# A change to a kernel

A Trainium2 kernel in raw Bass. Each change is traced through the code before it is run; then its result is given, and at the end why.

## The inputs

From the reference program:

~~~python
kernel_name = 'mk_decoder_preln_d2_seqx_r4_00a3cb'
~~~

The reference program's inputs, by name, type and shape:

~~~text
x: float32 [4, 512, 256]
ctx_1024: float32 [4, 1024, 256]
L0_attn_Wq: float32 [256, 256]
L0_attn_bq: float32 [256]
L0_attn_Wk: float32 [256, 256]
L0_attn_bk: float32 [256]
L0_attn_Wv: float32 [256, 256]
L0_attn_bv: float32 [256]
L0_xattn_gamma_media: float32 [256]
L0_xattn_beta_media: float32 [256]
L0_xattn_gamma_lat: float32 [256]
L0_xattn_beta_lat: float32 [256]
L0_xattn_Wq: float32 [256, 1024]
L0_xattn_bq: float32 [1024]
L0_xattn_Wkv: float32 [256, 2048]
L0_xattn_bkv: float32 [2048]
L0_xattn_Wo: float32 [1024, 256]
L0_xattn_bo: float32 [256]
L0_ffn_w1: float32 [1024, 256]
L0_ffn_conv_w: float32 [1024, 1, 3]
L0_ffn_conv_b: float32 [1024]
L0_ffn_w2: float32 [256, 1024]
L1_attn_Wq: float32 [256, 256]
L1_attn_bq: float32 [256]
L1_attn_Wk: float32 [256, 256]
L1_attn_bk: float32 [256]
L1_attn_Wv: float32 [256, 256]
L1_attn_bv: float32 [256]
L1_attn_Wo: float32 [256, 256]
L1_attn_bo: float32 [256]
L1_xattn_Wq: float32 [256, 256]
L1_xattn_bq: float32 [256]
L1_xattn_Wk: float32 [256, 256]
L1_xattn_bk: float32 [256]
L1_xattn_Wv: float32 [256, 256]
L1_xattn_bv: float32 [256]
L1_xattn_Wo: float32 [256, 256]
L1_xattn_bo: float32 [256]
L1_ffn_Wg: float32 [256, 8]
L1_ffn_bg: float32 [8]
L1_ffn_W1: float32 [8, 256, 256]
L1_ffn_b1: float32 [8, 256]
L1_ffn_W2: float32 [8, 256, 256]
L1_ffn_b2: float32 [8, 256]
~~~

## The kernel

This version passes the check below. Parts that the changes do not touch are left out, as marked.

~~~python
import concourse.bass as bass
import numpy as np
from concourse import mybir
from contextlib import ExitStack
F32 = mybir.dt.float32
F16 = mybir.dt.float16
BF16 = mybir.dt.bfloat16
ALU = mybir.AluOpType
ACT = mybir.ActivationFunctionType
AX = mybir.AxisListType
B, S, D = 4, 512, 256
NCTX = 1024
P = 128
NT = S // P
DC = D // P
# ... lines 16 to 21 left out
LH, LD = 16, 16
HR = 48
SR = HR + 2
# ... lines 25 to 27 left out
NE = 8
# ... lines 29 to 39 left out
NW = _n
WCH = 8
assert NW % WCH == 0
WC = NW // WCH
# ... lines 44 to 60 left out
        self.sem = ctx.enter_context(nc.semaphore(name))
# ... lines 62 to 64 left out
class Order:
    def __init__(self, eng, sem):
        self.eng, self.sem, self.n, self.base, self.open = eng, sem, 0, 0, []
# ... lines 68 to 70 left out
    def wait(self, lag=0):
        self.eng.wait_ge(self.sem, self.base + self.n - lag)
    def link(self, ins):
        self.mark(ins)
        self.wait()
# ... lines 76 to 82 left out
def decoder(nc, x_dram, ctx_dram, ctxT_dram, w_dram, moe_in, tern_in, col_in, row_in, b2_in, mask_in,
            rope_q_in, rope_k_in, ident_in, ident16_in, out):
    c_ = ExitStack()
    with c_:
# ... lines 87 to 90 left out
        wh, wl = sb("wh", [P, NW], F16), sb("wl", [P, NW], F16)
# ... lines 92 to 99 left out
        b2 = sb("b2", [NE, D])
        b2h, b2l = sb("b2h", [NE, D], F16), sb("b2l", [NE, D], F16)
# ... lines 102 to 104 left out
        ident = sb("ident", [P, P])
        ident16 = sb("ident16", [P, P], F16)
# ... lines 107 to 124 left out
        sel = sb("sel", [P, 4, 4, P], F16)
        k_pad = sb("k_pad", [P, 1])
# ... lines 127 to 147 left out
        stage = lay.take([WCH, WC])
# ... lines 149 to 198 left out
        VW = LD + 1
# ... lines 200 to 221 left out
        const_in, mask_in_s, mask_set, table_in, pads_set = (sig("const_in"), sig("mask_in"), sig("mask_set"), sig("table_in"),
                                                          sig("pads_set"))
        w_in = [sig(f"w_in{i}") for i in range(WCH)]
        w_hi, w_lo, b2_hi = sig("w_hi"), sig("w_lo"), sig("b2_hi")
        t_in, t_sum, t_all, t_done = sig("t_in"), sig("t_sum"), sig("t_all"), sig("t_done")
# ... lines 227 to 230 left out
        sel_set = sig("sel_set")
# ... lines 232 to 271 left out
        def W(name, c, n0, n):
            width = next(w_ for k_, _, w_ in RESIDENT if k_ == name)
            at = OFF[name] + c * width + n0
            return wh[:, bass.ds(at, n)], wl[:, bass.ds(at, n)]
# ... lines 276 to 289 left out
        CTX_DST = [both(cT, slice(None), slice(None), slice(512 * k, 512 * k + 512)) for k in range(3)]
# ... lines 291 to 324 left out
        SELF_SELECT, SELF_VALUE = (2, 4, 6, 7, 8, 9, 10), (3, 5, 11, 12)
        CROSS_SELECT, CROSS_VALUE = (3, 7, 11, 12, 14, 15, 16), (1, 2, 5, 6, 9, 10, 18, 19)
        MODES = [Mode(0, 1, 0, 0, 0), Mode(1, 2, 39, 40, 64)]
        assert [m.n_slots for m in MODES] == [39, 71]
        block = c_.enter_context(nc.Block())
        @block.sync
        def _(sp):
            def load_context(t):
                sp.dma_start(ctx_tok, ctx_dram[bass.ds(t, 1)].rearrange("b (i p) d -> p (b i) d", p=P)).then_inc(c_in.sem, 16)
            sp.sem_inc(x_out.sem, 1)
            for k in range(2):
                sp.dma_start(tstage[k], tern_in[k]).then_inc(t_in.sem, 16)
            for k in range(WCH):
                if k == 2:
                    for dst, src in [(col, col_in), (row, row_in), (b2, b2_in), (ident, ident_in), (ident16, ident16_in)]:
                        sp.dma_start(dst[:], src).then_inc(const_in.sem, 16)
                if k == 4:
                    load_context(0)
                if k == 5:
                    sp.dma_start(mask_raw, mask_in).then_inc(mask_in_s.sem, 16)
                sp.dma_start(stage[:, k, :], w_dram[:, WC * k:WC * k + WC]).then_inc(w_in[k].sem, 16)
            for dst, src in [(rope_q, rope_q_in), (rope_k, rope_k_in)]:
                sp.dma_start(dst[:], src).then_inc(table_in.sem, 16)
            sp.wait_ge(w_lo.sem, WCH)
            sp.wait_ge(t_done.sem, 2)
            def transpose_hi(b, n, s_, later):
                sp.wait_ge(s_hi.sem, s_hi.at(b, n + 1))
                alone(sp)
                if later:
                    sp.wait_ge(o_mm.sem, o_mm.at(b, n - 1))
                    alone(sp)
                sp.dma_start_transpose(xpT[s_][0], xq[s_][0]).then_inc(th_in[s_].sem, 16)
            def transpose_lo(b, n, s_):
                sp.wait_ge(s_lo.sem, s_lo.at(b, n + 1))
                alone(sp)
                sp.dma_start_transpose(xpT[s_][1], xq[s_][1]).then_inc(tl_in[s_].sem, 16)
            with sp.Fori(0, B) as b:
                sp.wait_ge(x_out.sem, x_out.at(b, 0))
                alone(sp)
                sp.dma_start(x[:], x_dram[bass.ds(b, 1)].rearrange("b (i p) d -> p (b i) d", p=P)).then_inc(x_in.sem, 16)
                for n in range(2):
                    transpose_hi(b, n, n, False)
                    transpose_lo(b, n, n)
                with sp.Fori(0, NTI // 2 - 1) as it:
                    for s_ in range(2):
                        transpose_hi(b, 2 * it + 2 + s_, s_, True)
                        transpose_lo(b, 2 * it + 2 + s_, s_)
                sp.wait_ge(xo_added.sem, xo_added.at(b, 2))
                alone(sp)
                sp.dma_start(craw, ctxT_dram[bass.ds(b, 1)].rearrange("b (c p) t -> p (b c) t", p=P)).then_inc(craw_in.sem, 16)
                def shift_rows(mode, g_):
                    sp.wait_ge(sl_free.sem, sl_free.at(b, mode.slot0 + mode.z_shift[g_] + 1))
                    alone(sp)
                    for e in range(2):
                        for part in range(2):
                            r0 = 64 * e + HR + part
                            sp.dma_start(qs[r0:r0 + 1, 2 * g_:2 * g_ + 2, :], sh[8 * e:8 * e + 8, g_ % 2, part, :])\
# ... lines 382 to 385 left out
                for done, n in ((lv_mm, 6), (k_st, LH), (q_st, LH)):
                    sp.wait_ge(done.sem, done.at(b, n))
                    alone(sp)
                sp.dma_start(arena[:, HE:HE * 2 * NE], moe_in[:, 0:HE * (2 * NE - 1)]).then_inc(raw_in.sem, 16)
                sp.dma_start(raw_last, moe_in[:, HE * (2 * NE - 1):HE * 2 * NE]).then_inc(raw_in.sem, 16)
                for g_ in range(1, GROUPS):
                    if g_ == GROUPS - 1:
                        sp.wait_ge(b_mm.sem, b_mm.at(b, MODES[1].tile0 + MODES[1].tiles // 2))
                        alone(sp)
                        load_context((b + 1) % B)
                    shift_rows(MODES[1], g_)
                sp.wait_ge(e_added.sem, e_added.at(b, NE))
                alone(sp)
                sp.dma_start(out[bass.ds(b, 1)].rearrange("b (i p) d -> p (b i) d", p=P), x[:]).then_inc(x_out.sem, 16)
            sp.wait_ge(x_out.sem, x_out.at(B, 0))
        @block.gpsimd
        def _(pool):
            nc.gpsimd.memset(ones, 1.0).then_inc(pads_set.sem, 1)
            for t in (*y_pad, *akT_pad):
                nc.gpsimd.memset(t[:, :, 0:BL], 0.0).then_inc(pads_set.sem, 1)
                nc.gpsimd.memset(t[:, :, BL + S:], 0.0).then_inc(pads_set.sem, 1)
            nc.gpsimd.memset(sel[:], 0.0).then_inc(pads_set.sem, 1)
            pool.wait_ge(const_in.sem, 16 * 5)
            pool.wait_ge(mask_in_s.sem, 16)
            nc.gpsimd.tensor_copy(mask[:], mask_raw).then_inc(mask_set.sem, 1)
            def add_rotated(b, j):
                pool.wait_ge(rp_mul.sem, rp_mul.at(b, j + 1))
                nc.gpsimd.tensor_tensor(rt[:, j % 2, 0, :], rt[:, j % 2, 0, :], rt[:, j % 2, 1, :], ALU.add)\
                  .then_inc(rp_sum.sem, 1)
            def split_context(b):
# ... lines 416 to 421 left out
                for c in range(DC):
                    pool.wait_ge(cr_hi.sem, cr_hi.at(b, c + 1))
                    alone(pool)
                    nc.gpsimd.tensor_tensor(crT[1][:, c, :], craw[:, c, :], crT[0][:, c, :], ALU.subtract).then_inc(cr_lo.sem, 1)
            def split_experts(b):
                pool.wait_ge(raw_in.sem, raw_in.at(b, 32))
                alone(pool)
                for k in range(2 * NE):
                    if k:
                        pool.wait_ge(ew_lo.sem, ew_lo.at(b, k))
                        alone(pool)
                    nc.gpsimd.tensor_copy(ew[:, k, 0, :], raw[k]).then_inc(ew_hi.sem, 1)
                    pool.wait_ge(ew_hi.sem, ew_hi.at(b, k + 1))
                    nc.gpsimd.tensor_tensor(ew[:, k, 1, :], raw[k], ew[:, k, 0, :], ALU.subtract).then_inc(ew_lo.sem, 1)
            def next_rows(t):
                pool.dma_start(y[:], x_dram[bass.ds(t, 1)].rearrange("b (i p) d -> p (b i) d", p=P)).then_inc(y_in.sem, 16)
            def context_rstd(t):
                pool.wait_ge(c_var.sem, c_var.at(t, 1))
                for k in range(2):
                    nc.gpsimd.tensor_tensor(c_rstd[:, NT * k:NT * k + NT], c_ve[:, NT * k:NT * k + NT],
                                            col[:, COL["half"]:COL["half"] + NT], ALU.pow).then_inc(c_rs.sem, 1)
            def next_rstd(t):
                pool.wait_ge(n_var.sem, n_var.at(t, 1))
# ... lines 445 to 450 stand in the diff
                for k in range(6):
                    if k == 4:
                        add_rotated(b, 0)
                    pool.wait_ge(var_ready.sem, var_ready.at(b, k + 1))
                    nc.gpsimd.tensor_tensor(rstd[:], ve[:], col[:, COL["half"]:COL["half"] + NT], ALU.pow)\
                      .then_inc(rstd_ready.sem, 1)
                    if k == 3:
                        split_context(b)
                    if k == 4:
                        for j in range(1, 4):
                            add_rotated(b, j)
                        split_experts(b)
                        context_rstd(b + 1)
                pool.wait_ge(y_t.sem, y_t.at(b, 14))
                alone(pool)
                next_rows((b + 1) % B)
                next_rstd(b + 1)
        @block.tensor
        def _(pe):
            mm = nc.tensor.matmul
# ... lines 471 to 486 left out
            def keep_warm(n, bank):
                for _ in range(n):
                    mm(ps[:, bank, :], ident16[:], wh[:, 0:512], start=True, stop=True)
            def transpose_y(b, k, at=(0, 1)):
                for i in range(NT):
                    pe.wait_ge(y_ready.sem, y_ready.at(b, Y_FIRST[k] + i + 1))
                    for c in range(DC):
                        last = nc.tensor.transpose(ps[:, at[c], P * i:P * i + P], y[:, i, P * c:P * c + P], ident[:])
                        if i == NT - 1:
                            last.then_inc(y_t.sem, 1)
            def transpose_context(t):
                for half in range(2):
                    for i in range(NT):
                        pe.wait_ge(c_ready.sem, c_ready.at(t, NT * half + i + 1))
                        for c in range(DC):
                            last = nc.tensor.transpose(ps[:, 4 + 2 * half + c, P * i:P * i + P],
                                                       ctx_tok[:, NT * half + i, P * c:P * c + P], ident[:])
                            if i == NT - 1:
                                last.then_inc(c_t.sem, 1)
            def transpose_next(t):
                pe.wait_ge(c_aff.sem, c_aff.at(t, 4))
                for i in range(NT):
                    pe.wait_ge(n_ready.sem, n_ready.at(t, i + 1))
                    for c in range(DC):
                        last = nc.tensor.transpose(ps[:, 6 + c, P * i:P * i + P], y[:, i, P * c:P * c + P], ident[:])
                        if i == NT - 1:
                            last.then_inc(n_t.sem, 1)
            def transpose_chunk(c, bank):
                for i in range(NT):
                    last = nc.tensor.transpose(ps[:, bank, P * i:P * i + P], y[:, i, P * c:P * c + P], ident[:])
                last.then_inc(y_t.sem, 1)
# ... lines 518 to 529 stand in the diff
                        pe.wait_ge(e_added.sem, e_added.at(b, 0))
                    pairs = [(W(name, c, P * m, P), both(yT, slice(None), c)) for c in range(DC)]
                    last = product(ps[:, 2 + j, :], pairs) if j else first_product(b, 0, ps[:, 2, :], pairs, False, n_hi, n_lo)
                    last.then_inc(a_proj.sem, 1)
                for j in range(NT + 1):
                    last = product(ps[:, (6, 6, 7, 7, 0)[j], D * (j % 2):D * (j % 2) + D],
                                   [(both(y_pad, slice(None), c, slice(P * j, P * j + P)), W("av", c, 0, D))
                                    for c in range(DC)])
                    if j % 2 or j == NT:
                        last.then_inc(a_proj.sem, 1)
                pe.wait_ge(a_lo.sem, a_lo.at(b, 4))
                for p_ in range(4):
                    last = product(ps[:, 1 + p_ // 2, 256 * (p_ % 2):256 * (p_ % 2) + 256],
                                   [(both(aqT, slice(None), c, slice(P * p_, P * p_ + P)),
                                     both(akT_pad, slice(None), c, slice(P * p_, P * p_ + 2 * P))) for c in range(DC)])
                last.then_inc(a_scores.sem, 1)
                pe.wait_ge(a_lo.sem, a_lo.at(b, 7))
                pe.wait_ge(c_lo.sem, c_lo.at(b, 4))
                for n in range(2):
                    unit(b, 0, 0, FIRST[n], None, FIRST_BANK[n])
                keep_warm(4, 6)
                pe.wait_ge(a_exp.sem, a_exp.at(b, 1))
                for n in range(8):
                    last = nc.tensor.transpose(ps[:, 3 + n // 4, P * (n % 4):P * (n % 4) + P],
                                               a_p[:, n // 2, P * (n % 2):P * (n % 2) + P], ident[:])
# ... lines 555 to 557 left out
                for p_ in range(4):
                    last = product(ps[:, 5 + p_ // 2, 256 * (p_ % 2):256 * (p_ % 2) + 256],
                                   [(both(a_pT, slice(None), 2 * p_ + kc), both(av, slice(None), p_ + kc))
# ... lines 561 to 563 left out
            def unit(b, h, par, k, free, bank=7):
                if free is not None:
                    pe.wait_ge(u_lo.sem, u_lo.at(b, free))
                if k < 3:
                    last = product(ps[:, bank, :], [(W("xkv", c, h * XD, XD), both(cT, slice(None), c, slice(512 * k, 512 * k + 512)))
                                                 for c in range(DC)])
                elif k == 3:
                    last = product(ps[:, bank, :], [(W("xq", c, h * XD, XD), both(cT, slice(None), c, slice(NCTX, NKV)))
                                                 for c in range(DC)])
                else:
                    for t in range(4):
                        a0 = P * (4 * (k - 4) + t)
                        last = product(ps[:, bank, P * t:P * t + P],
                                       [(both(cT, slice(None), c, slice(a0, a0 + P)), W("xkv", c, h * XD + XIN, XD))
                                        for c in range(DC)])
                last.then_inc(u_mm.sem, 1)
            def scores(b, par, i, n=None):
                if n is not None:
                    pe.wait_ge(s_exp.sem, s_exp.at(b, n - 1))
                for t in range(3):
                    last = product(ps[:, 3 * (i % 2) + t, :], [(both(qT[par], slice(None), slice(P * i, P * i + P)),
                                                                both(kT[par], slice(None), slice(512 * t, 512 * t + 512)))])
                last.then_inc(s_mm.sem, 1)
            def project(h, tiles):
                for i in tiles:
                    (oh, ol), (wh_, wl_) = both(oT, slice(None), h, slice(P * i, P * i + P)), W("xo", h, 0, D)
# ... lines 590 to 638 left out
            def latent(b):
# ... lines 640 to 642 left out
                unit_sums = [(W("xkv", c, 0, XD), both(cT, slice(None), c, slice(NCTX, NKV))) for c in (1, 0)]
# ... lines 644 to 663 left out
            def bitnet(b):
# ... lines 665 to 667 left out
                def early_transposes(m):
                    pe.wait_ge(h_silu.sem, h_silu.at(b, m + 1))
                    for i in range(2):
                        last = nc.tensor.transpose(ps[:, 4 + 2 * i + m // 4, P * (m % 4):P * (m % 4) + P],
                                                   g[:, m, P * i:P * i + P], ident[:])
# ... lines 673 to 689 left out
                for i in range(2, NT):
                    pe.wait_ge(g_scaled.sem, g_scaled.at(b, i - 1))
                    for m in range(NM):
                        last = nc.tensor.transpose(ps[:, 4 + 2 * (i % 2) + m // 4, P * (m % 4):P * (m % 4) + P],
                                                   g[:, m, P * i:P * i + P], ident[:])
                    last.then_inc(g_t.sem, 1)
                for j in range(NT + 1):
                    if j < NT:
# ... lines 698 to 700 left out
                        dst = ps[:, j % 2, :].bitcast(F16)
                        for m in range(NM):
                            last = nc.tensor.transpose(dst[:, P * m:P * m + P], gi[:, j % 2, P * m:P * m + P], ident16[:])
# ... lines 704 to 713 left out
            def score_slot(b, mode, a):
# ... lines 715 to 722 left out
                for e in range(2):
                    rows = slice(64 * e, 64 * e + 64)
                    mm(ps[:, 2 * (z % 2) + e, :], qs[rows, 2 * g_ + pp, P * i:P * i + P],
                       ks[rows, 2 * g_ + pp, 512 * ch:512 * ch + 512], start=True, stop=True).then_inc(sl_mm.sem, 1)
            def shift_slot(b, mode, g_):
# ... lines 728 to 732 left out
                mm(ps[0:16, 2 * (z % 2), 0:P], nmx[:, g_ % 2, 0].rearrange("p e c i -> p (e c i)"), ident[:],
# ... lines 734 to 741 left out
            def turned_scores(b, mode, t, j):
# ... lines 743 to 752 left out
                rows = slice(64 * e, 64 * e + 64)
                mm(ps[:, 4 + n % 3, :], ks[rows, 2 * g_ + pp, P * kt:P * kt + P], qs[rows, 2 * g_ + pp, :],
                   start=True, stop=True).then_inc(b_mm.sem, 1)
            def weigh(b, mode, t, half):
# ... lines 757 to 763 left out
                cols = slice(S // 2 * half, S // 2 * half + S // 2)
# ... lines 765 to 768 left out
            def output_slot(b, mode, g_):
# ... lines 770 to 772 left out
                for i in range(NT):
                    last = nc.tensor.transpose(ps[:, 2 * (z % 2), P * i:P * i + P], o32[:, g_ % 2, P * i:P * i + P], ident[:])
                last.then_inc(sl_mm.sem, 2)
            def self_product(b, j):
                name, m = ("sk", "sq")[j % 2], j // 2
                pairs = [(W(name, c, P * m, P), both(yT, slice(None), c)) for c in range(DC)]
                last = product(ps[:, 4 + j, :], pairs) if j else first_product(b, 2, ps[:, 4, :], pairs, False)
                last.then_inc(lq_mm.sem, 1)
            def self_value(b, i):
                if i == 0:
                    pe.wait_ge(lq_lo.sem, lq_lo.at(b, 2 * DC))
                last = product(ps[:, 6 + i // 2, D * (i % 2):D * (i % 2) + D],
                               [(both(yT, slice(None), c, slice(P * i, P * i + P)), W("sv", c, 0, D)) for c in range(DC)])
                if i % 2:
                    last.then_inc(lv_mm.sem, 1)
            def cross_value(b, i):
                if i % 2 == 0 and i:
                    pe.wait_ge(lv_hi.sem, lv_hi.at(b, 2 + i // 2))
                last = product(ps[:, 7, D * (i % 2):D * (i % 2) + D],
                               [(both(crT, slice(None), c, slice(P * i, P * i + P)), W("cv", c, 0, D)) for c in range(DC)])
                if i % 2:
                    last.then_inc(lv_mm.sem, 1)
            def select(d_, src, kinds, p_, t0):
                c, jj = divmod(p_, 4)
                for part in range(2):
                    last = mm(d_, sel[:, kinds + part, jj, :], src[part][:, c, t0:t0 + 512], start=(part == 0), stop=(part == 1))
# ... lines 799 to 833 left out
            def attend(b, m_):
# ... lines 835 to 861 left out
                for i in range(NT):
                    d_, pairs = ps[:, TILE_BANK[i], 0:D], [(both(yT, slice(None), c, slice(P * i, P * i + P)),
# ... lines 864 to 877 left out
            def rope_product(b, j):
# ... lines 879 to 882 left out
                src = [both(yT, slice(None), c) if j >= 4 else both(crT, slice(None), c, slice(t0, t0 + 512)) for c in range(DC)]
                for s_, name in enumerate((("cq", "cqs") if j >= 4 else ("ck", "cks"))):
                    d_, pairs = ps[:, 4 + 2 * (j % 2) + s_, :], [(W(name, c, P * m, P), src[c]) for c in range(DC)]
# ... lines 886 to 897 left out
            def expert_hidden(b, e, par):
                for m in range(DC):
                    last = product(ps[:, 2 * par + m, :],
                                   [(tuple(ewc[:, bass.ds(2 * e * EW + HE * part + D * c + P * m, P)] for part in range(2)),
                                     both(zT, slice(None), c)) for c in range(DC)])
                    last.then_inc(e_h.sem, 1)
            def expert_out(b, e, par):
                pe.wait_ge(e_split.sem, e_split.at(b, e + 1))
                pe.wait_ge(e_added.sem, e_added.at(b, e))
                for i in range(NT):
                    last = product(ps[:, 4 + i // 2, D * (i % 2):D * (i % 2) + D],
                                   [(both(hgT[par], slice(None), c, slice(P * i, P * i + P)),
# ... lines 910 to 912 left out
            def routed(b):
# ... lines 914 to 918 left out
                for i in range(NT):
                    d_, pairs = ps[:, 2, NE * i:NE * i + NE], [(both(zT, slice(None), c, slice(P * i, P * i + P)),
# ... lines 921 to 927 left out
                for i in range(NT):
                    last = mm(ps[0:NE, 3, P * i:P * i + P], oh[:, i, 0:NE], ident16[:], start=True, stop=True)
# ... lines 930 to 932 left out
                for i in range(NT):
                    d_ = ps[:, 4 + i // 2, D * (i % 2):D * (i % 2) + D]
                    mm(d_, mT[0:NE, P * i:P * i + P], b2h[:], start=True, stop=False)
                    last = mm(d_, mT[0:NE, P * i:P * i + P], b2l[:], start=False, stop=True)
# ... lines 937 to 949 left out
                routed(b)
        @block.scalar
        def _(act):
            A = nc.scalar.activation
            for k in range(WCH):
                act.wait_ge(w_in[k].sem, 16)
                A(wh[:, WC * k:WC * k + WC], stage[:, k, :], ACT.Copy).then_inc(w_hi.sem, 1)
            act.wait_ge(const_in.sem, 16 * 5)
            A(b2h[:], b2[:], ACT.Copy).then_inc(b2_hi.sem, 1)
            def load_table(slot, func):
                A(warm[:, slot:slot + 1], col[:, 0:1], func)
            def context_affine(t):
                for n in range(4):
                    act.wait_ge(c_t.sem, c_t.at(t, n + 1))
                    A(caff[:, n, :], ps[:, 4 + n, :], ACT.Identity, bias=C("bm", n % 2), scale=C("gm", n % 2)).then_inc(c_aff.sem, 1)
            def context_hi(t):
                for n in range(4):
                    act.wait_ge(c_aff.sem, c_aff.at(t, n + 1))
                    A(CTX_DST[n // 2][0][:, n % 2, :], caff[:, n, :], ACT.Copy).then_inc(c_hi.sem, 1)
            def next_hi(t):
# ... lines 970 to 975 stand in the diff
            def split_hi(b, k, dst, bias=None, only=range(DC)):
                for c in only:
                    act.wait_ge(y_t.sem, y_t.at(b, 2 * k + c + 1))
                    if bias:
                        A(dst[0][:, c, :], ps[:, c, :], ACT.Identity, bias=C(bias, c)).then_inc(y_hi.sem, 1)
                    else:
                        A(dst[0][:, c, :], ps[:, c, :], ACT.Copy).then_inc(y_hi.sem, 1)
            def unit_hi(b, h, par, k, n, bank=7):
                act.wait_ge(u_mm.sem, u_mm.at(b, n + 1))
                alone(act)
                if k < 3:
                    A(kT[par][0][:, 512 * k:512 * k + 512], ps[:, bank, :], ACT.Identity, bias=C("xbk", h)).then_inc(u_hi.sem, 1)
                elif k == 3:
                    A(qT[par][0], ps[:, bank, :], ACT.Identity, bias=C("xbq", h)).then_inc(u_hi.sem, 1)
                else:
                    A(v[par][0][:, 4 * (k - 4):4 * (k - 4) + 4, :].rearrange("p a n -> p (a n)"), ps[:, bank, :], ACT.Copy)\
                        .then_inc(u_hi.sem, 1)
            def windowed(b):
                load_table(0, ACT.Exp)
                for j in range(7):
# ... lines 996 to 1088 left out
            def values_hi(b, n, t, bank):
                act.wait_ge(lv_mm.sem, lv_mm.at(b, n + 1))
                A(v17[:, 2 * t:2 * t + 2, :, 0:LD], ps[:, bank, :].rearrange("p (t h d) -> p t h d", t=2, d=LD), ACT.Copy)\
# ... lines 1092 to 1113 left out
            def rotated_hi(b, j):
                act.wait_ge(rp_sum.sem, rp_sum.at(b, j + 1))
                t0 = 512 * (j % 2)
                dst = dq[0][:, j - 4, :] if j >= 4 else dk[0][:, j // 2, t0:t0 + 512]
                A(dst, rt[:, j % 2, 0, :], ACT.Copy).then_inc(rp_hi.sem, 1)
# ... lines 1119 to 1123 left out
            def stacked_k(b, m_, p_):
                act.wait_ge(sel_mm.sem, sel_mm.at(b, LH * m_ + 2 * p_ + 1))
                n = (S, NCTX)[m_]
                A(ks[:, p_, 0:n], banks(4, 1 + m_), ACT.Identity, bias=k_pad[:]).then_inc(k_st.sem, 1)
            def stacked_q(b, m_, p_):
                act.wait_ge(sel_mm.sem, sel_mm.at(b, LH * m_ + 2 * p_ + 2))
                A(qs[:, p_, :], ps[:, 5 + m_, :], ACT.Copy, scale=(LD ** -0.5, 1.0)[m_]).then_inc(q_st.sem, 1)
# ... lines 1131 to 1182 left out
        def _(dve):
            V = nc.vector
            own = Order(dve, dve_own.sem)
            TT, TS_, STT = V.tensor_tensor, V.tensor_scalar, V.scalar_tensor_tensor
            for signal in (u_lo, e_added, e_split, rp_lo):
                dve.sem_inc(signal.sem, 1)
            def weights_lo(k):
                dve.wait_ge(w_hi.sem, k + 1)
                at = slice(WC * k, WC * k + WC)
                TT(wl[:, at], stage[:, k, :], wh[:, at], ALU.subtract).then_inc(w_lo.sem, 1)
            def ternary(k):
                own.link(TS_(tstage[k], tstage[k], msc[:, k:k + 1], ROUND, ALU.mult, ALU.add))
                own.link(TS_(tstage[k], tstage[k], ROUND, -1.0, ALU.subtract, ALU.max))
                TS_(tern[:, k, :], tstage[k], 1.0, None, ALU.min).then_inc(t_done.sem, 1)
            dve.wait_ge(t_in.sem, 32)
            for k in range(2):
                V.tensor_reduce(wsum[:, k:k + 1], tstage[k], AX.X, ALU.add, apply_absolute_value=True).then_inc(t_sum.sem, 1)
            weights_lo(0)
            dve.wait_ge(t_all.sem, 1)
            own.link(TS_(mw[:], ps[:, 0, 0:2], 1.0 / (D * HID), 1e-5, ALU.mult, ALU.max))
            own.link(V.reciprocal(msc[:], mw[:]))
# ... lines 1204 to 1221 stand in the diff
                for i in range(first, NT):
                    stats(src, i)
                own.wait()
                alone(dve)
                for i in range(NT):
                    own.mark(V.bn_aggr(mv[:, i, :], st[:, i, :]))
                own.wait()
                TS_(ve[:], mv[:, :, 1], 1e-5, None, ALU.add).then_inc(var_ready.sem, 1)
            def normalise(b, k, src, dst, done=y_ready.sem):
                dve.wait_ge(rstd_ready.sem, rstd_ready.at(b, k + 1))
                for i in range(NT):
                    TS_(dst[:, i, :], src[:, i, :], mv[:, i, 0:1], rstd[:, i:i + 1], ALU.subtract, ALU.mult).then_inc(done, 1)
            def norm(b, k, src, dst, first=0, done=y_ready.sem):
                moments(b, k, src, first)
                normalise(b, k, src, dst, done)
            def context_moments(t):
                dve.wait_ge(c_in.sem, c_in.at(t, 16))
                for i in range(2 * NT):
                    own.mark(V.bn_stats(c_st[:, i, :], ctx_tok[:, i, :]))
                own.wait()
                alone(dve)
                for i in range(2 * NT):
                    own.mark(V.bn_aggr(c_mv[:, i, :], c_st[:, i, :]))
                own.wait()
                TS_(c_ve[:], c_mv[:, :, 1], 1e-5, None, ALU.add).then_inc(c_var.sem, 1)
            def context_rows(t):
                for i in range(2 * NT):
                    if i % NT == 0:
                        dve.wait_ge(c_rs.sem, c_rs.at(t, i // NT + 1))
                    TS_(ctx_tok[:, i, :], ctx_tok[:, i, :], c_mv[:, i, 0:1], c_rstd[:, i:i + 1], ALU.subtract, ALU.mult)\
                        .then_inc(c_ready.sem, 1)
            def context_lo(t, half):
                for n in range(2 * half, 2 * half + 2):
                    dve.wait_ge(c_hi.sem, c_hi.at(t, n + 1))
                    TT(CTX_DST[half][1][:, n % 2, :], caff[:, n, :], CTX_DST[half][0][:, n % 2, :], ALU.subtract).then_inc(c_lo.sem, 1)
# ... lines 1257 to 1260 left out
            def next_moments(t):
                own.wait()
                alone(dve)
                for i in range(NT):
                    own.mark(V.bn_aggr(mv[:, i, :], st[:, i, :]))
                own.wait()
                TS_(ve[:], mv[:, :, 1], 1e-5, None, ALU.add).then_inc(n_var.sem, 1)
            def next_rows(t):
                dve.wait_ge(n_rs.sem, n_rs.at(t, 1))
                for i in range(NT):
                    TS_(y[:, i, :], y[:, i, :], mv[:, i, 0:1], rstd[:, i:i + 1], ALU.subtract, ALU.mult).then_inc(n_ready.sem, 1)
            def next_lo(t):
                for c in range(DC):
                    dve.wait_ge(n_hi.sem, n_hi.at(t, c + 1))
                    TT(yT[1][:, c, :], ps[:, 6 + c, :], yT[0][:, c, :], ALU.subtract).then_inc(n_lo.sem, 1)
            def split_lo(b, k, dst, bias=None):
                for c in range(DC):
                    dve.wait_ge(y_hi.sem, y_hi.at(b, 2 * k + c + 1))
                    if bias:
                        ins = STT(dst[1][:, c, :], ps[:, c, :], C(bias, c), dst[0][:, c, :], ALU.add, ALU.subtract)
                    else:
                        ins = TT(dst[1][:, c, :], ps[:, c, :], dst[0][:, c, :], ALU.subtract)
                    ins.then_inc(y_lo.sem, 1)
            def add_rows(bias):
                own.link(TT(x[:], x[:], rows4(R(bias)), ALU.add))
            def unit_lo(b, h, par, k, n, bank=7):
                dve.wait_ge(u_hi.sem, u_hi.at(b, n + 1))
                if k < 3:
                    sl = slice(512 * k, 512 * k + 512)
                    ins = STT(kT[par][1][:, sl], ps[:, bank, :], C("xbk", h), kT[par][0][:, sl], ALU.add, ALU.subtract)
                elif k == 3:
                    ins = STT(qT[par][1], ps[:, bank, :], C("xbq", h), qT[par][0], ALU.add, ALU.subtract)
                else:
                    sl = slice(4 * (k - 4), 4 * (k - 4) + 4)
                    ins = TT(v[par][1][:, sl, :].rearrange("p a n -> p (a n)"), ps[:, bank, :],
                             v[par][0][:, sl, :].rearrange("p a n -> p (a n)"), ALU.subtract)
                ins.then_inc(u_lo.sem, 1)
            def windowed(b):
                for j in range(2):
                    dve.wait_ge(a_proj.sem, a_proj.at(b, j + 1))
                    TS_(aff[:, j, :], ps[:, 2 + j, :], C("abq", j), float(D) ** -0.5, ALU.add, ALU.mult).then_inc(a_q.sem, 1)
                for j in range(7):
                    dve.wait_ge(a_hi.sem, a_hi.at(b, j + 1))
                    if j < 2:
                        ins = TT(aqT[1][:, j, :], aff[:, j, :], aqT[0][:, j, :], ALU.subtract)
                    elif j < 4:
                        ins = STT(akT[1][:, j - 2, :], ps[:, 2 + j, :], C("abk", j - 2), akT[0][:, j - 2, :], ALU.add, ALU.subtract)
                    elif j < 6:
                        t0 = 2 * (j - 4)
                        ins = TT(av[1][:, t0:t0 + 2, :].rearrange("p a n -> p (a n)"), ps[:, 2 + j, :],
                                 av[0][:, t0:t0 + 2, :].rearrange("p a n -> p (a n)"), ALU.subtract)
                    else:
                        ins = TT(av[1][:, NT, :], ps[:, 0, 0:D], av[0][:, NT, :], ALU.subtract)
# ... lines 1314 to 1319 left out
                own.link(TT(a_s, banks(1, 2).rearrange("p (a n) -> p a n", a=4), mask[:], ALU.add))
                V.tensor_reduce(nm[:, 0:4], a_s, AX.X, ALU.max, negate=True).then_inc(a_max.sem, 1)
                unit_lo(b, 0, 0, FIRST[0], 0, FIRST_BANK[0])
                dve.wait_ge(a_exp.sem, a_exp.at(b, 1))
                own.link(V.reciprocal(rs[:], sums[:]))
                unit_lo(b, 0, 0, FIRST[1], 1, FIRST_BANK[1])
                dve.wait_ge(a_pthi.sem, a_pthi.at(b, 1))
                TT(a_pT[1].rearrange("p a n -> p (a n)"), banks(3, 2), a_pT[0].rearrange("p a n -> p (a n)"), ALU.subtract)\
# ... lines 1328 to 1330 left out
                for i in range(NT):
                    own.mark(STT(x[:, i, :], ps[:, 5 + i // 2, D * (i % 2):D * (i % 2) + D], rs[:, i:i + 1], x[:, i, :],
                                 ALU.mult, ALU.add))
                own.wait()
            def maxes(b, n, i):
                dve.wait_ge(s_mm.sem, s_mm.at(b, n + 1))
                s_ = banks(3 * (i % 2), 3)
                TS_(s_, s_, -XS, None, ALU.mult, ALU.min, accum_out=nm[:, i:i + 1]).then_inc(s_max.sem, 1)
            def scale_of(b, n, i):
                dve.wait_ge(s_exp.sem, s_exp.at(b, n + 1))
                own.link(V.reciprocal(rs[:, i:i + 1], sums[:, i:i + 1]))
                TS_(rs[:, i:i + 1], rs[:, i:i + 1], PSC, None, ALU.mult).then_inc(s_rs.sem, 1)
            def scaled_lo(b, n, i, turn=None):
# ... lines 1344 to 1346 left out
                STT(xq[i % 2][1], xp[:, i % 2, :], rs[:, i:i + 1], xq[i % 2][0], ALU.mult, ALU.subtract).then_inc(s_lo.sem, 1)
            def output_full(b, h):
                dve.wait_ge(o_mm.sem, o_mm.at(b, NT * (h + 1)))
                TS_(rt_o, ps[:, 6, :], 1.0 / PSC, C("xbv", h), ALU.mult, ALU.add).then_inc(o_q.sem, 1)
            def output_lo(b, h):
                dve.wait_ge(o_hi.sem, o_hi.at(b, h + 1))
                TT(oT[1][:, bass.ds(h, 1), :].rearrange("p a n -> p (a n)"), rt_o,
                   oT[0][:, bass.ds(h, 1), :].rearrange("p a n -> p (a n)"), ALU.subtract).then_inc(o_lo.sem, 1)
# ... lines 1355 to 1371 left out
            def latent(b):
# ... lines 1373 to 1378 left out
                TS_(aff[:, 0, :], ps[:, LAT_AT[0], :], C("gl", 0), C("bl", 0), ALU.mult, ALU.add).then_inc(aff_done.sem, 1)
                dve.wait_ge(y_hi.sem, y_hi.at(b, 1))
                own.link(TS_(aff[:, 1, :], ps[:, LAT_AT[1], :], C("gl", 1), C("bl", 1), ALU.mult, ALU.add))
                dve.wait_ge(y_hi.sem, y_hi.at(b, 2))
                for c in (1, 0):
                    TT(CTX_DST[2][1][:, c, :], aff[:, c, :], CTX_DST[2][0][:, c, :], ALU.subtract).then_inc(y_lo.sem, 1)
# ... lines 1385 to 1398 left out
                for k in range(2):
                    dve.wait_ge(xo_mm.sem, xo_mm.at(b, k + 1))
                    src = ps[:, 0:2, 0:D] if k else ps[:, 7, :].rearrange("p (a n) -> p a n", a=2)
                    TT(x[:, 2 * k:2 * k + 2, :], src, x[:, 2 * k:2 * k + 2, :], ALU.add).then_inc(xo_added.sem, 1)
# ... lines 1403 to 1406 left out
            def scales(slots, src, scale_of_w=None, ready=None):
                am, ri, sc, iv = (slots[:, r] for r in range(4))
                own.link(V.tensor_reduce(am, src, AX.X, ALU.max, apply_absolute_value=True))
                own.link(TS_(am, am, 1e-5, None, ALU.max))
                own.link(V.reciprocal(ri, am))
                ins = TS_(sc, ri, 127.0, None, ALU.mult)
# ... lines 1413 to 1416 left out
                if scale_of_w is None:
                    own.mark(TS_(iv, am, 1.0 / 127.0, None, ALU.mult))
                else:
                    own.mark(TS_(iv, am, 1.0 / 127.0, scale_of_w, ALU.mult, ALU.mult))
                own.wait()
                return (sc, iv) if ready is None else iv
            def bitnet(b):
# ... lines 1424 to 1426 left out
                for i in range(NT):
                    own.mark(TS_(y[:, i, :], y[:, i, :], sc[:, i:i + 1], ROUND, ALU.mult, ALU.add))
                own.wait()
                own.link(TS_(y[:], y[:], ROUND, 127.0, ALU.subtract, ALU.min))
                for i in range(NT):
                    TS_(y[:, i, :], y[:, i, :], -128.0, iv[:, i:i + 1], ALU.max, ALU.mult).then_inc(y_ready.sem, 1)
                split_lo(b, 1, yT)
                for k in range(3):
                    own.mark(V.memset(hp[:, k, 0:1], 0.0))
                    own.mark(V.memset(hp[:, k, 1 + S:2 + S], 0.0))
                own.wait()
                def tap(m, k):
                    src, dst = hp[:, m % 3, k:k + S], conv[:, m % 2, k, :]
                    if k == 0:
                        dve.wait_ge(h_pad.sem, h_pad.at(b, m + 1))
                        own.mark(TS_(dst, src, C("cw", 3 * m), C("cb", m), ALU.mult, ALU.add))
                        return
                    ins = STT(dst, src, C("cw", 3 * m + k), conv[:, m % 2, k - 1, :], ALU.mult, ALU.add)
# ... lines 1445 to 1464 left out
                def quantise(i):
                    q = i % 2
                    dve.wait_ge(g_scaled.sem, g_scaled.at(b, i + 1))
                    own.mark(TS_(gt[:, q, :], gt[:, q, :], ROUND, -128.0, ALU.subtract, ALU.max))
# ... lines 1469 to 1471 left out
                    TS_(gi[:, q, :], gt[:, q, :], 127.0, None, ALU.min).then_inc(g_quant.sem, 1)
                def add_tile(j, iv):
                    dve.wait_ge(f_mm.sem, f_mm.at(b, j + 1))
                    STT(x[:, j, :], ps[:, 2 + j % 2, 0:D], iv, x[:, j, :], ALU.mult, ALU.add).then_inc(f_added.sem, 1)
# ... lines 1476 to 1487 left out
            def max_slot(b, mode, a):
# ... lines 1489 to 1491 left out
                V.tensor_reduce(nmx[:, g_ % 2, ch, :, pp, i], ps[:, 2 * (z % 2):2 * (z % 2) + 2, :], AX.X, ALU.max, negate=True)\
                    .then_inc(sl_free.sem, 1)
                if mode.nch == 2 and (a + 1) % mode.per_group == 0:
                    dve.wait_ge(sl_free.sem, sl_free.at(b, mode.slot0 + z + 1))
                    both_ch = nmx[:, g_ % 2].rearrange("p k e c i -> p k (e c i)")
                    TT(both_ch[:, 0], both_ch[:, 0], both_ch[:, 1], ALU.min).then_inc(nm_done.sem, 1)
            def shift_split(b, mode, g_):
# ... lines 1499 to 1502 left out
                src = ps[0:16, 2 * (z % 2), 0:P]
                own.link(TS_(sh[0:16, g_ % 2, 0, :], src, 1.0 / 64.0, None, ALU.mult))
                STT(sh[0:16, g_ % 2, 1, :], src, 1.0 / 64.0, sh[0:16, g_ % 2, 0, :], ALU.mult, ALU.subtract)\
# ... lines 1506 to 1513 left out
            def outputs(b, mode, g_):
# ... lines 1515 to 1519 left out
                own.link(V.reciprocal(rl[:], o[:, :, :, LD]))
                d0 = D // GROUPS * g_
                TT(y[:, :, d0:d0 + D // GROUPS].rearrange("p i (j d) -> p i j d", d=LD), o[:, :, :, 0:LD],
                   rl[:].unsqueeze(3).to_broadcast([P, NT, LH // GROUPS, LD]), ALU.mult)\
                    .then_inc((sl_free if g_ < GROUPS - 1 else y_ready).sem, 1)
            def rotate(b, j):
# ... lines 1526 to 1532 left out
                r_ = rt[:, j % 2]
                for s_ in range(2):
                    last = STT(r_[:, s_, :], ps[:, 4 + 2 * (j % 2) + s_, :], C(names[s_], m), tab[:, s_, :], ALU.add, ALU.mult)
                last.then_inc(rp_mul.sem, 1)
            def rotate_sum(b, j):
                r_ = rt[:, j % 2]
                dve.wait_ge(rp_mul.sem, rp_mul.at(b, j + 1))
                dve.wait_ge(rp_sum.sem, rp_sum.at(b, j))
                TT(r_[:, 0, :], r_[:, 0, :], r_[:, 1, :], ALU.add).then_inc(rp_sum.sem, 1)
            def rotated_lo(b, j):
# ... lines 1543 to 1545 left out
                TT(lo, rt[:, j % 2, 0, :], hi, ALU.subtract).then_inc(rp_lo.sem, 1)
            def attend(b, m_):
# ... lines 1548 to 1554 left out
                for t in range(mode.steps):
# ... lines 1556 to 1559 left out
                    if m_ == 1 and mode.upto(2 * t) < mode.n_scores == mode.upto(2 * t + 2):
                        context_moments(b + 1)
                        context_rows(b + 1)
# ... lines 1563 to 1567 left out
                for i in range(NT + 1):
                    if i < NT:
                        dve.wait_ge(lx_mm.sem, lx_mm.at(b, NT * m_ + i + 1))
                        TT(x[:, i, :], ps[:, TILE_BANK[i], 0:D], x[:, i, :], ALU.add).then_inc(lx_added.sem, 1)
# ... lines 1572 to 1574 left out
            def self_lo(b, j):
# ... lines 1576 to 1578 left out
                STT(lo, ps[:, 4 + j, :], C(("sbk", "sbq")[j % 2], c), hi, ALU.add, ALU.subtract).then_inc(lq_lo.sem, 1)
            def first_q(b, m_):
                dve.wait_ge(sel_mm.sem, sel_mm.at(b, LH * m_ + 2))
                TS_(qs[:, 0, :], ps[:, 5 + m_, :], (LD ** -0.5, 1.0)[m_], None, ALU.mult).then_inc(q_st.sem, 1)
            def self_attention(b):
                norm(b, 3, x, y, NT)
                split_lo(b, 2, yT)
                V.memset(v17[:, :, :, LD:VW], 1.0).then_inc(ones_set.sem, 1)
# ... lines 1587 to 1608 left out
            def split_hidden(b, e, par):
                dve.wait_ge(e_gelu.sem, e_gelu.at(b, 2 * e + 2))
                own.link(V.tensor_copy(hgT[par][0], hg[:, par, :, :]))
                TT(hgT[par][1], hg[:, par, :, :], hgT[par][0], ALU.subtract).then_inc(e_split.sem, 1)
            def add_expert(b, e, par):
                dve.wait_ge(e_y.sem, e_y.at(b, e + 1))
                for i in range(NT):
                    last = STT(x[:, i, :], ps[:, 4 + i // 2, D * (i % 2):D * (i % 2) + D],
                               lg[:, 4, i, bass.ds(e, 1)], x[:, i, :], ALU.mult, ALU.add)
                last.then_inc(e_added.sem, 1)
                dve.wait_ge(e_added.sem, e_added.at(b, e + 1))
            def routed(b):
# ... lines 1621 to 1623 left out
                own.link(TT(lg[:, 0], ps[:, 2, 0:NT * NE].rearrange("p (t e) -> p t e", t=NT), rows4(R("bg", NE)), ALU.add))
                own.link(V.tensor_reduce(lg[:, 1, :, 0], lg[:, 0], AX.X, ALU.max))
                own.link(TT(lg[:, 2], lg[:, 0], lg[:, 1, :, 0:1].to_broadcast([P, NT, NE]), ALU.is_ge))
                own.link(TT(lg[:, 3], lg[:, 2], rows4(R("order", NE)), ALU.mult))
                own.link(V.tensor_reduce(lg[:, 1, :, 1], lg[:, 3], AX.X, ALU.max))
                own.link(TT(lg[:, 4], lg[:, 3], lg[:, 1, :, 1:2].to_broadcast([P, NT, NE]), ALU.is_equal))
                V.tensor_copy(lg[:, 5, :, :].bitcast(F16)[:, :, 0:NE], lg[:, 4]).then_inc(r_onehot.sem, 1)
                dve.wait_ge(r_b2.sem, r_b2.at(b, 1))
                own.link(TT(x[:], banks(4, 2).rearrange("p (a n) -> p a n", a=NT), x[:], ALU.add))
                split_hidden(b, 0, 0)
                for e in range(NE):
                    if e < NE - 1:
                        split_hidden(b, e + 1, (e + 1) % 2)
                    add_expert(b, e, e % 2)
                    if e < 2:
                        context_lo(b + 1, e)
                    elif e == 2:
                        next_stats(b + 1)
                    elif e == 3:
                        next_moments(b + 1)
                    elif e == 4:
                        next_rows(b + 1)
# ... lines 1646 to 1654 stand in the diff
            next_lo(0)
            with dve.Fori(0, B) as b:
                own.enter(b, 0, OWN_PER_BATCH)
                windowed(b)
                latent(b)
                bitnet(b)
                self_attention(b)
                cross_attention(b)
                routed(b)
                own.leave(B)
def chunks(w):
    k, n = w.shape
    return w.reshape(k // P, P, n).transpose(1, 0, 2).reshape(P, -1)
def columns(v_):
    return v_.reshape(-1, P).T
def swap_halves(w):
    s = w.shape
    return w.reshape(s[:-1] + (LH, 2, LD // 2))[..., ::-1, :].reshape(s)
def window_mask():
# ... lines 1674 to 1680 left out
def rope_table(n, scale):
    inv = np.float32(1.0) / np.float32(10000.0) ** (np.arange(0, LD, 2, dtype=np.float32) / np.float32(LD))
# ... lines 1683 to 1685 left out
    c = np.tile(np.concatenate([cos, cos]), (P // LD, 1))
    s = np.tile(np.concatenate([-sin, sin]), (P // LD, 1))
    return (np.stack([c, s], 1) * scale).astype(np.float32)
def kernel(**inputs):
# ... lines 1690 to 1713 left out
    arrays = {
        "x": i["x"], "ctx": i["ctx_1024"], "ctx_t": i["ctx_1024"].transpose(0, 2, 1), "weights": weights,
        "experts": experts, "ternary": ternary, "cols": np.concatenate(cols, 1),
        "rows": np.broadcast_to(rows, (P, NROW)), "b2": i["L1_ffn_b2"], "window": window_mask(),
        "rope_q": rope_table(S, LD ** -0.5), "rope_k": rope_table(NCTX, 1.0),
# ... lines 1719 to 1722 left out
    aps = [nc.dram_tensor(k, v_.shape, mybir.dt.from_np(v_.dtype), kind="ExternalInput").ap() for k, v_ in arrays.items()]
    out = nc.dram_tensor("out", (B, S, D), F32, kind="ExternalOutput").ap()
# ... lines 1725 to 1727 left out
~~~

## The check

Each version is built for the chip and then run in the instruction-level simulator with its race detector on. The run must end, and the outputs must be finite and agree with the reference within bounds. A version can fail by a data race, a semaphore race, a deadlock, NaN or inf, wrong values, a read of memory that it has not written, or a refusal by the build. The simulator fills memory that was never written with NaN and refuses most reads of bytes that still belong to an earlier tile. The race detector takes semaphore waits and drains, with what follows from them, as order. Queue order serves between TensorE's matmuls and transposes, except in the row-tile case below; on another engine it does not order a compute instruction's write after an earlier compute instruction's read, whatever the distance. It also counts as data races, when nothing orders them, two engines on one PSUM bank and 32-partition quadrant, reads included; two matmuls from different row tiles of one tiling mode into one bank and quadrant; and two Pool instructions in which different Q7 cores both read or both write the same 16 partitions, the cores being counted from each operand's start partition. A wait on an engine's compute instruction covers its earlier compute instructions. Most reads of SBUF or PSUM bytes last written under another tensor's name are refused, padding included.

## Change 1, to the kernel above

~~~diff
--- before.py
+++ after.py
@@ -445,6 +445,11 @@
                 nc.gpsimd.tensor_tensor(rstd[:], ve[:], col[:, COL["half"]:COL["half"] + NT], ALU.pow)\
                   .then_inc(n_rs.sem, 1)
             next_rows(0)
+            pool.wait_ge(t_done.sem, 2)
+            for k in range(3, 5):
+                pool.wait_ge(w_hi.sem, k + 1)
+                at = slice(WC * k, WC * k + WC)
+                nc.gpsimd.tensor_tensor(wl[:, at], stage[:, k, :], wh[:, at], ALU.subtract).then_inc(w_lo.sem, 1)
             context_rstd(0)
             next_rstd(0)
             with pool.Fori(0, B) as b:
@@ -518,12 +523,12 @@
             pe.wait_ge(pads_set.sem, 10)
             pe.wait_ge(t_sum.sem, 2)
             mm(ps[:, 0, 0:2], ones, wsum[:], start=True, stop=True).then_inc(t_all.sem, 1)
+            pe.wait_ge(const_in.sem, 16 * 5)
+            transpose_context(0)
+            transpose_next(0)
             pe.wait_ge(t_done.sem, 2)
             pe.wait_ge(w_lo.sem, WCH + 1)
             pe.wait_ge(sel_set.sem, 6)
-            pe.wait_ge(const_in.sem, 16 * 5)
-            transpose_context(0)
-            transpose_next(0)
             def windowed(b):
                 for j, (name, m) in enumerate([("aq", 0), ("aq", 1), ("ak", 0), ("ak", 1)]):
                     if j == 2:
@@ -970,6 +975,7 @@
                 for c in range(DC):
                     act.wait_ge(n_t.sem, n_t.at(t, c + 1))
                     A(yT[0][:, c, :], ps[:, 6 + c, :], ACT.Copy).then_inc(n_hi.sem, 1)
+            act.wait_ge(w_lo.sem, WCH + 1)
             context_affine(0)
             context_hi(0)
             next_hi(0)
@@ -1204,18 +1210,6 @@
             for k in range(2):
                 ternary(k)
                 weights_lo(k + 1)
-            for k in range(3, WCH):
-                weights_lo(k)
-            dve.wait_ge(pads_set.sem, 10)
-            src = ident16[:].rearrange("p (j e d) -> p j e d", j=4, e=2)
-            for kind, r_ in ((0, 0), (0, 1), (1, 2), (2, 0), (2, 2), (3, 1)):
-                dst = sel[:, kind].rearrange("p j (e n) -> p j e n", e=2)[:, :, :, LD * r_:LD * r_ + LD]
-                TS_(dst, src, 1.0, None, ALU.mult).then_inc(sel_set.sem, 1)
-            pad = ident[:].rearrange("p (e n) -> p e n", e=2)[:, :, HR:SR]
-            own.link(V.tensor_reduce(k_pad[:], pad, AX.XY, ALU.add))
-            own.link(TS_(k_pad[:], k_pad[:], 64.0, None, ALU.mult))
-            dve.wait_ge(b2_hi.sem, 1)
-            TT(b2l[:], b2[:], b2h[:], ALU.subtract).then_inc(w_lo.sem, 1)
             def stats(src, i):
                 own.mark(V.bn_stats(st[:, i, :], src[:, i, :]))
             def moments(b, k, src, first=0):
@@ -1646,9 +1640,21 @@
                     elif e == 6:
                         next_lo(b + 1)
             context_moments(0)
-            context_rows(0)
+            for k in range(5, WCH):
+                weights_lo(k)
+            dve.wait_ge(pads_set.sem, 10)
+            src = ident16[:].rearrange("p (j e d) -> p j e d", j=4, e=2)
+            for kind, r_ in ((0, 0), (0, 1), (1, 2), (2, 0), (2, 2), (3, 1)):
+                dst = sel[:, kind].rearrange("p j (e n) -> p j e n", e=2)[:, :, :, LD * r_:LD * r_ + LD]
+                TS_(dst, src, 1.0, None, ALU.mult).then_inc(sel_set.sem, 1)
+            pad = ident[:].rearrange("p (e n) -> p e n", e=2)[:, :, HR:SR]
+            own.link(V.tensor_reduce(k_pad[:], pad, AX.XY, ALU.add))
+            own.link(TS_(k_pad[:], k_pad[:], 64.0, None, ALU.mult))
+            dve.wait_ge(b2_hi.sem, 1)
+            TT(b2l[:], b2[:], b2h[:], ALU.subtract).then_inc(w_lo.sem, 1)
             next_stats(0)
             next_moments(0)
+            context_rows(0)
             for half in range(2):
                 context_lo(0, half)
             next_rows(0)
~~~

### Trace

1. Hunks in order.
- Pool: after `next_rows(0)`, waits `t_done >= 2`, then for k = 3, 4 waits `w_hi >= k+1`, writes `wl` chunk k from `stage`, `wh`, increments `w_lo`.
- PE: `const_in` wait, `transpose_context(0)`, `transpose_next(0)` move above the waits on `t_done`, `w_lo >= WCH + 1 = 9`, `sel_set >= 6`.
- ACT: new `act.wait_ge(w_lo.sem, WCH + 1)` before `context_affine(0)`.
- DVE: chunks 3..7, `sel`, `k_pad`, `b2l` leave the first block; chunks 5..7 and the rest go after `context_moments(0)`. `context_rows(0)` moves behind `next_moments(0)`.

2. Count of `w_lo`. DVE gives chunks 0, 1, 2 (`weights_lo(0)`, `weights_lo(k + 1)` for k = 0, 1), then 5, 6, 7, then `b2l`: 7. Pool gives 3, 4: 2. Total 9 = WCH + 1, matching PE and ACT.

3. Does another wait on `w_lo` name an intermediate value? SP has `sp.wait_ge(w_lo.sem, WCH)`, that is 8 of 9. Formerly all nine came from DVE in order, so 8 meant the eight chunks. Now two engines increment it. Value 8 can be met by DVE's 7 plus Pool's chunk 3 alone, with chunk 4 outstanding, or by DVE's 6 plus Pool's 2. Different sets of increments satisfy the one wait.

4. What does that wait guard? It stands before the batch loop with `t_done >= 2`; after it SP loads `x`, issues transposes and later loads `craw` and the arena. `stage = lay.take([WCH, WC])` is in a shared layout, so the wait protects `stage` from later overwriting. With `b2l` counted and chunk 4 of Pool not, SP may proceed while Pool still reads `stage[:, 4, :]`. Whether `x` overlaps `stage` is not printed; later loads follow other waits. Independently of bytes, the wait is one that different increments can meet.

5. Is some order between DVE and Pool forcing one set? Pool's two come after `t_done >= 2`, which DVE increments in `ternary(1)`, before `weights_lo(2)`. Then Pool waits `w_hi >= 4` and 5, from ACT. DVE's 5..7 wait `w_hi >= 6..8`. Nothing on DVE before `b2l` waits for Pool's `w_lo`: `pads_set >= 10` comes from memsets before, and `context_moments(0)` waits only on `c_in` and DVE's own `dve_own`. `next_stats(0)` lies after `b2l` in the new text. So DVE's seventh increment may come before or after Pool's second; the eighth increment is undetermined.

6. Deadlock question: ACT waits `w_lo >= 9` before `context_affine(0)`. The nine need `w_hi` 1..8 (ACT, before), `b2_hi` (ACT, before), `pads_set` (Pool, before), `t_done`. `ternary` needs `t_all`, from PE's first matmul, before the transposes. Pool reaches its loop after `const_in` and `mask_in_s`, loads from SP issued ahead of SP's waits. `next_rows(0)` on Pool is only a DMA. No cycle there.

7. PE next: `transpose_context(0)` waits `c_ready >= 4`, from `context_rows(0)`, which waits `c_rs`, from Pool `context_rstd(0)`, waiting `c_var` of `context_moments(0)`. Pool gets there after `w_hi >= 5`. `next_moments(0)` precedes `context_rows(0)` and needs `st` and `y_in` only; its `n_var` feeds `next_rstd(0)`. `transpose_next(0)` waits `c_aff >= 4`, from ACT after `w_lo` 9, which DVE and Pool meet without PE. `next_rows(0)` on DVE comes after `context_lo`, which waits `c_hi` from ACT, which needs `c_t` from PE: PE gives `c_t` in `transpose_context`, before its `n_ready` wait. The chain runs forward and closes.

8. PSUM: `ps[:, 0, 0:2]` is read by DVE in `ternary`'s preamble; moved transposes use banks 4 to 7. No sharing with bank 0. ACT's new wait covers cT writes against `stage`, if they alias: value 9 includes all readers of `stage`, so that access is ordered.

9. Pool operands: `tensor_tensor` on SBUF F32 and F16 with subtract, the kind already used in `split_context`. Legal. Pool's `wl` chunk writes are disjoint from DVE's columns. PE's later reads of `wl`, `sel`, `b2l` sit after `w_lo >= 9` and `sel_set >= 6`. `k_pad` and `ident` reads precede `b2l` on DVE; `const_in` before the `ident16` read on DVE reaches it through `pads_set` no, but through `b2_hi` only afterwards.

10. Correction to step 9: the `ident16` read on DVE needs the `ident16` load complete; ACT waits `const_in` before `b2_hi`, yet that wait comes after `sel`. The old order was the same, save that chunks 3 and 4 preceded on DVE too and `context_moments(0)` came after; whether lines 1204 to 1221's neighbours hold a wait on `const_in` is left out in part.

11. Weighing: the certain finding is SP's wait for 8 of a semaphore that DVE and Pool now both raise to 9 without mutual order, on every schedule. A data race on `stage` depends on unprinted overlap. The forecast is a semaphore race.

Verdict before the run: it fails with a semaphore race (chance of passing: 10 in 100).

### Result

The version failed with a semaphore race.

~~~text
SemaphoreRace: DVE (I-7473) increments semaphore 114:w_lo from 8 to 9 and is not ordered after SP (I-73)'s wait for it >= 8, which can be met by Pool (I-283) (incremented it to 4), Pool (I-285) (incremented it to 5) and also by Pool (I-283) (incremented it to 4) and this update: on hardware the wait may pass after either.
~~~

## Trying a fix

Step 3 found it: SP (I-73) waits for 8 of `w_lo`'s nine increments, so DVE's I-7473, from 8 to 9, can replace a Pool one, I-283 or I-285. SP must wait for all nine, as PE and ACT do.

~~~diff
--- before.py
+++ after.py
@@ -346,5 +346,5 @@
             for dst, src in [(rope_q, rope_q_in), (rope_k, rope_k_in)]:
                 sp.dma_start(dst[:], src).then_inc(table_in.sem, 16)
-            sp.wait_ge(w_lo.sem, WCH)
+            sp.wait_ge(w_lo.sem, WCH + 1)
             sp.wait_ge(t_done.sem, 2)
             def transpose_hi(b, n, s_, later):
~~~

Only one set of increments makes nine: seven from DVE and two from Pool, so no printed wait on `w_lo` can be met by different sets. The new risk is a cycle through SP, but the loads those nine need are issued above its wait, and `b2l` waits for nothing SP issues later. A data race between the moved setup and bytes shared with `stage` could still have been hidden, since the layout is mostly left out. Chance of passing: 85 in 100.

The patched version passed the check.

The run confirms that waiting for all nine removes the semaphore race, and no second fault appeared; the patched version was not run on a chip. The patch cures the fault and keeps the whole change. SP now also waits for `b2l`, which the eight chunks alone do not require. The message lets I-7473 stand in for I-285 alone, not for I-283: Pool's first increment is in both sets that it lists. The printed waits of PE and ACT already ask for 9 and need no mending.

## Why change 1 failed

An increment that a wait did not count is safe if ordered after the wait or after the counted increments. Before the change, DVE's order put `b2l`'s after all eight.

On a chip SP could pass early, as the message says. Whether bytes suffer is open: the first load behind it goes to `x`, whose place relative to `stage` is not printed, and SP's transposes wait on `s_hi`, likely reached only after PE's own wait for 9.

The trace in hindsight. Steps 3 and 5 decided it: a wait for 8 of 9, and no order between `b2l`'s increment and Pool's second.

Step 7, "waits `c_ready >= 4`", is incomplete: the waits are `c_ready.at(t, NT * half + i + 1)`, counts 1 to 8 within the batch. Its "which DVE and Pool meet without PE" is false: both need `t_all`, from PE's first matmul, as step 6 says. That matmul comes before the moved transposes, so the chain still closes.

Step 10, "is left out in part", is false: lines 1204 to 1221 stand whole in the diff, the DVE lines around them are printed, and none shows a `const_in` wait. The patched version keeps that `ident16` read and was not refused.

Step 7's claim that `next_moments(0)` needs "`st` and `y_in` only" rests on the left-out `next_stats`. The patched version's run ended, which settles the deadlock doubt in steps 6 and 7 for the simulator. Overlap of `x` and `stage`, step 4, stays open.

To carry over. When part of a run of increments moves to a second engine, recheck every wait on that semaphore for less than the full total: an intermediate value no longer says which increments arrived, unless each increment that the wait does not count is ordered after the wait or after those it counts.
